# A change to a kernel

A Trainium2 kernel in raw Bass. Each change is traced through the code before it is run; then its result is given, and at the end why.

## The inputs

The reference program's inputs, by name, type and shape:

~~~text
x: float32 [128, 128, 128]
adj: float32 [128, 128]
L0_gnn_Wg0: float32 [128, 128]
L0_gnn_bg0: float32 [128]
L0_gnn_Wg1: float32 [128, 128]
L0_gnn_bg1: float32 [128]
L0_gnn_Wih: float32 [4, 512, 128]
L0_gnn_Whh: float32 [4, 512, 128]
L0_gnn_bih: float32 [4, 512]
L0_gnn_bhh: float32 [4, 512]
L1_gnn_W: float32 [128, 384]
L2_gnn_W1: float32 [256, 128]
L2_gnn_b1: float32 [256]
L2_gnn_g1: float32 [256]
L2_gnn_be1: float32 [256]
L2_gnn_W2: float32 [128, 256]
L2_gnn_b2: float32 [128]
L2_gnn_g2: float32 [128]
L2_gnn_be2: float32 [128]
L3_gnn_W: float32 [3, 128, 128]
L3_gnn_bias: float32 [128]
~~~

## The kernel

This version passes the check below. Parts that the changes do not touch are left out, as marked.

~~~python
from contextlib import ExitStack
import concourse.bass as bass
from concourse import mybir
ALU = mybir.AluOpType
ACT = mybir.ActivationFunctionType
AX = mybir.AxisListType
F32 = mybir.dt.float32
F32R = mybir.dt.float32r
BF16 = mybir.dt.bfloat16
P = 128
EPS = 1e-5
MASKED = -1e30
LANES = 3
LB = 8
LC = LB * P
HALF = LC // 2
GB = 4
GC = GB * P
# ... lines 19 to 154 left out
def wait_if(eng, sem, value):
    if not (isinstance(value, int) and value <= 0):
        eng.wait_ge(sem, value)
def gnn_stack(nc, x_sbd, adj, adjT, Wg0, bg0, Wg1, bg1, WihT, WhhT, bih, bhh, Wqkv, W1T, b1, g1, be1,
              W2T, b2, g2, be2, W3, bias3, out_tbd):
    B = x_sbd.shape[1]
    UNITS = B // LB
    GROUPS = B // GB
# ... lines 163 to 169 left out
    def units_of(lane):
        return (UNITS - lane + LANES - 1) // LANES
    def cycles(order, do):
        for at, (what, n, unit) in enumerate(order):
            do(at, what, n, unit, unit % LANES, unit // LANES)
    def groups(eng, order, do, pairs=2):
        for head in range(2 * pairs):
            for what, part, late in order:
                if head >= late:
                    do(what, part, head - late, (head - late) % 2)
        with eng.Fori(pairs, GROUPS // 2) as i:
            for head in range(2):
                for what, part, late in order:
                    do(what, part, i * 2 + (head - late), (head - late) % 2)
        for head in range(GROUPS, GROUPS + max(late for _, _, late in order)):
            for what, part, late in order:
                if late > head - GROUPS:
                    do(what, part, head - late, (head - late) % 2)
    def late_groups(eng, order, do):
        def head_of(head, at):
            for what, part, late in order:
                if not isinstance(head, int) or 0 <= head - late < GROUPS:
                    do(what, part, head - late, (at - late) % 4)
        warm = 8
        for head in range(warm):
            head_of(head, head)
        with eng.Fori(warm // 4, GROUPS // 4) as i:
            for at in range(4):
                head_of(i * 4 + at, at)
        for head in range(GROUPS, GROUPS + max(late for _, _, late in order)):
            head_of(head, head)
    ctx = ExitStack()
    with ctx:
        def sb(name, cols, dt=F32):
            return ctx.enter_context(nc.sbuf_tensor(name, [P, cols], dt))
        def sem(name):
            return ctx.enter_context(nc.semaphore(name))
        def lane_sems(name):
            return [sem(f"{name}_{s}") for s in range(LANES)]
# ... lines 209 to 212 left out
        banks = ctx.enter_context(nc.psum_tensor("banks", [P, 8, 512], F32))
        xs_all = sb("x_all", B * P)
        consts = sb("consts", 1024)
        mask = sb("mask", GC, BF16)
        ident_bf = sb("ident_bf", P, BF16)
        HOME = {("aggregate", 0): 7, ("attend", 0): 4, ("attend", 1): 4, ("attend", 2): 4, ("attend", 3): 4,
                ("back", 0): 4, ("first", 0): 6, ("first", 1): 5, ("keys", 0): 6, ("probT", 0): 4, ("probT", 1): 4,
                ("probT", 2): 6, ("probT", 3): 5, ("queries", 0): 7, ("turn", 0): 7, ("values", 0): 5}
        def home(what, part=0):
            return banks[:, HOME[(what, part)], :]
        class Area:
            def __init__(self, whole, at=0):
                self.whole, self.at = whole, at
            def take(self, cols):
                self.at += cols
                assert self.at <= self.whole.shape[1], (self.at, self.whole.shape)
                return self.whole[:, self.at - cols:self.at]
        def pair(pool, cols):
            return (pool.take(cols), pool.take(cols))
        def cut(hl, a, b):
# ... lines 233 to 239 stand in the diff
        bn_cols = c.take(16)
        bn_work = c.take(32)
        small = [c.take(6 * LB + 6 * LB) for _ in range(LANES)]
        maxes = c.take(GB * HEADS)
        shift_cols = c.take(2 * GB)
        hat_work = c.take(8)
        ones_sq = c.take(P)
        wqkv = sb("wqkv", 3 * P)[:, :]
        early = ExitStack()
        r = Area(early.enter_context(nc.sbuf_tensor("early_rounded", [P, LANES * 4 * LC + 2 * (7 * 4 + 1) * P + 4 * P],
                                                    F32R)))
        order = list(range(1, LANES)) + [0]
        mid_h = {lane: (pair(r, LC), pair(r, LC)) for lane in order}
        mid_r = [mid_h[lane][0] for lane in range(LANES)]
        h_r = [mid_h[lane][1] for lane in range(LANES)]
# ... lines 255 to 259 left out
        f = Area(early.enter_context(nc.sbuf_tensor("early_scratch", [P, LANES * 9 * HALF + 2 * P], F32)))
        x_in = [f.take(LC) for _ in range(LANES)]
        h_f = [f.take(LC) for _ in range(LANES)]
        gate_all = [f.take(4 * HALF) for _ in range(LANES)]
        gate_f = [[g[:, j * HALF:(j + 1) * HALF] for j in range(4)] for g in gate_all]
        cell_f = [f.take(HALF) for _ in range(LANES)]
        hs_f = [g[O] for g in gate_f]
        adjT_f, wg1_f = f.take(P), f.take(P)
        h1_f = [g[:, 0:LC] for g in gate_all]
        mid2_f = [g[:, LC:2 * LC] for g in gate_all]
        w = Area(xs_all)
# ... lines 271 to 279 left out
            1, 0)))}
        def chunk(n):
            name, (hi, lo), k = CHUNKS[n]
            cols = slice(k * G4, (k + 1) * G4)
            return raw[name][:, cols], hi[:, cols], lo[:, cols]
# ... lines 285 to 295 stand in the diff
        agg_r = [pair(kept_r, GC) for _ in range(2)]
        mid = ExitStack()
        fm = Area(mid.enter_context(nc.sbuf_tensor("attention_scratch", [P, 18 * GC], F32)))
        xg, xT_f = fm.take(GC), fm.take(GC)
        q_f, k_f = fm.take(GC), fm.take(GC)
        prob = [fm.take(2 * HEADS * P) for _ in range(2)]
        probT = [fm.take(HEADS * P) for _ in range(GB)]
        vals = [fm.take(GB * HEADS * DH) for _ in range(2)]
        attT = fm.take(GC)
# ... lines 305 to 314 stand in the diff
        o_f = [f3.take(GC) for _ in range(2)]
        x2_back = [f3.take(GC) for _ in range(2)]
        hid_f = [[y3[u], y4[u]] for u in range(2)]
        late_small = f3.take(2 * 12 * 2 * GB)
        x2_away = nc.dram_tensor("x2_away", [P, B, P], F32, kind="Internal").ap()
        weights_in, lstm_weights_in, lstm_weights_lo = sem("weights_in"), sem("lstm_weights_in"), sem("lstm_weights_lo")
        mask_in, lstm_weights_hi = sem("mask_in"), sem("lstm_weights_hi")
        late_weights_in = sem("late_weights_in")
# ... lines 323 to 346 left out
        def each_batch(ap):
            return ap.unsqueeze(1).broadcast_to([P, LB // 2, P])
        def f32(ap):
            return ap.bitcast(F32)
        def by_batch(ap, n):
            return ap.rearrange("q (b t) -> q b t", b=n)
        def by_time(ap):
            return ap.rearrange("q (h t b) -> q h t b", h=2, b=LB // 2)
        def batch_major(ap, half):
            return ap[:, half * HALF:(half + 1) * HALF].rearrange("q (t b) -> q b t", b=LB // 2)
# ... lines 357 to 360 left out
        def windows(ap, step):
            p, t, half, nw, _ = step
            if half is not None:
                return ap[:, half * HALF:(half + 1) * HALF]
# ... lines 365 to 378 left out
        def bank(which, n):
            return banks[:, 4 * which + n, :]
# ... lines 381 to 385 left out
        def ln_statistics(dve, y, s, nb, work, base, done, negate=False):
# ... lines 387 to 390 left out
            dve.wait_ge(work, base + 1)
            nc.vector.tensor_tensor(d, st[:, :, 1], st[:, :, 4], ALU.subtract)
            nc.vector.scalar_tensor_tensor(out=m2, in0=st[:, :, 2], scalar=P * EPS, in1=st[:, :, 5],
                                           op0=ALU.add, op1=ALU.add).then_inc(work, 1)
            dve.wait_ge(work, base + 2)
            nc.vector.scalar_tensor_tensor(out=q, in0=d, scalar=0.25, in1=d, op0=ALU.mult, op1=ALU.mult)
            nc.vector.scalar_tensor_tensor(out=mean, in0=d, scalar=-0.5 if negate else 0.5, in1=st[:, :, 4],
                                           op0=ALU.mult, op1=ALU.subtract if negate else ALU.add).then_inc(work, 1)
            dve.wait_ge(work, base + 3)
            nc.vector.scalar_tensor_tensor(out=var, in0=m2, scalar=1.0 / P, in1=q,
                                           op0=ALU.mult, op1=ALU.add).then_inc(done, 1)
        def ln_moments(pool, s, nb, work, base, done):
            st, (d, m2, q, mean, var, half) = ln_cols(s, nb)
            pool.wait_ge(work, base + 1)
            nc.gpsimd.tensor_tensor(d, st[:, :, 1], st[:, :, 4], ALU.subtract)
            nc.gpsimd.tensor_tensor(m2, st[:, :, 2], st[:, :, 5], ALU.add).then_inc(work, 1)
            pool.wait_ge(work, base + 2)
            nc.gpsimd.tensor_tensor(half, d, minus_half[:, 0:nb], ALU.mult)
            nc.gpsimd.tensor_scalar(m2, m2, 1.0 / P, EPS, ALU.mult, ALU.add).then_inc(work, 1)
            pool.wait_ge(work, base + 3)
            nc.gpsimd.tensor_tensor(q, half, half, ALU.mult)
            nc.gpsimd.tensor_tensor(mean, half, st[:, :, 4], ALU.subtract).then_inc(work, 1)
            pool.wait_ge(work, base + 4)
            nc.gpsimd.tensor_tensor(var, m2, q, ALU.add).then_inc(done, 1)
# ... lines 415 to 445 left out
        adjk_made = sem("adjk_made")
        late_hi, late_lo = sem("late_hi"), sem("late_lo")
        agg_sums, agg_hi, agg_lo = sem("agg_sums"), sem("agg_hi"), sem("agg_lo")
        w1_sums, first_kept, bn1_done = half_sems("w1_sums"), half_sems("first_kept"), sem("bn1_done")
        bn_work_done, bn_var, bn_rstd = sem("bn_work_done"), sem("bn_var"), sem("bn_rstd")
        hid_kept = sem("hid_kept")
        w2_sums, z_kept, bn2_done = sem("w2_sums"), sem("z_kept"), sem("bn2_done")
# ... lines 453 to 459 stand in the diff
        def heads_of(ap):
            return ap.rearrange("q (h b j) -> q h b j", h=HEADS, b=GB // 2)
        def xcols(g, n=GC):
            if isinstance(g, int):
                return xs_all[:, g * n:(g + 1) * n]
            return xs_all[:, bass.ds(g * n, n)]
        def first_cols(m, g):
            if m == 0:
                return xcols(g)
# ... lines 469 to 474 stand in the diff
        @block.sync
        def _(sp):
            def load(dst, src, sem=weights_in):
                sp.dma_start(dst, src).then_inc(sem, 16)
            def weights_behind(unit):
                if unit == 2:
# ... lines 481 to 484 left out
                    for turn in range(HEADS):
                        cols, at = slice(turn * P, (turn + 1) * P), turn * DH
                        load(raw["adj"][0:P - at, cols], adj[at:P, :], mask_in)
                        if turn:
# ... lines 489 to 493 left out
            load(raw["bg0"], bg0.unsqueeze(0).broadcast_to([P, P]))
            load(raw["bg1"], bg1.unsqueeze(0).broadcast_to([P, P]))
            ORDER = order_of(SP_ORDER)
            def do(at_event, what, n, unit, lane, rr):
                if what == "load":
                    wait_if(sp, norm_work[lane], rr * 5 - 3)
                    sp.dma_start(by_batch(x_in[lane], LB), x_sbd[:, batches_of(unit), :])\
                      .then_inc(x_loaded[lane], 16)
                    weights_behind(unit)
            cycles(ORDER, do)
            for lane in range(1, LANES):
# ... lines 505 to 511 stand in the diff
                sp.dma_start(bn_cols[:, 6 + j:7 + j], v.unsqueeze(1)).then_inc(late_weights_in, 16)
            def rows(g):
                return slice(g * GB, g * GB + GB) if isinstance(g, int) else bass.ds(g * GB, GB)
            def put_away(g):
                sp.wait_ge(x2_kept, g + 1)
                sp.dma_start(x2_away[:, rows(g), :], by_batch(x2_f, GB)).then_inc(x2_stored, 16)
            put_away(0)
            with sp.Fori(1, GROUPS) as g:
                put_away(g)
            def fetch(g, u):
                if isinstance(g, int) and g == 0:
                    sp.wait_ge(x2_stored, 16 * GROUPS)
                    sp.wait_ge(bn1_done, 2 * GROUPS)
                wait_if(sp, y3_made, g - 1)
                sp.dma_start(by_batch(x2_back[u], GB), x2_away[:, rows(g), :]).then_inc(x2_loaded[u], 16)
            def put(g, u):
                sp.wait_ge(out_ready, g + 1)
                sp.dma_start(out_tbd[:, rows(g), :], by_batch(o_f[u], GB)).then_inc(out_stored[u], 16)
            for g in range(6):
                fetch(g, g % 2)
            with sp.Fori(0, GROUPS // 2 - 3) as i:
# ... lines 533 to 535 left out
            for g in range(GROUPS - 6, GROUPS):
                put(g, g % 2)
            for u in range(2):
                sp.wait_ge(out_stored[u], 16 * (GROUPS // 2))
        LATE = 5 + 1 + 6
        @block.gpsimd
        def _(pool):
            nc.gpsimd.memset(ident, 0.0).then_inc(ident_zero, 1)
# ... lines 544 to 548 left out
            nc.gpsimd.affine_select(out=ident, in_=ident, compare_op=ALU.not_equal, fill=1.0, base=0,
                                    pattern=[[-1, P]], channel_multiplier=1).then_inc(ident_one, 1)
# ... lines 551 to 555 left out
            def do(at_event, what, n, unit, lane, rr):
# ... lines 557 to 562 left out
                    ln_rstd(lane, LB).then_inc(rstds[lane], 1)
            cycles(ORDER[:-1], do)
            do_unit = do
            def last_unit():
                cycles(ORDER[-1:], do_unit)
# ... lines 568 to 575 stand in the diff
                        pool.wait_ge(x1_kept[0], 1)
                        for lane in range(LANES):
                            pool.wait_ge(gate_sums[lane], units_of(lane) * NGATE)
                    if isinstance(g, int) and g == 2:
                        for lane in range(LANES):
# ... lines 581 to 590 left out
                if what == "padd":
                    pool.wait_ge(y_made, g + 1)
                    nc.gpsimd.tensor_tensor(y_f, y_f, xcols(g), ALU.add).then_inc(y_sums, 1)
# ... lines 594 to 604 left out
            def split_late_weights():
                for n, (name, (hi, lo)) in enumerate(splits2):
                    pool.wait_ge(late_hi, n + 1)
                    nc.gpsimd.tensor_tensor(lo, raw2[name], f32(hi), ALU.subtract).then_inc(late_lo, 1)
            groups(pool, [("rstd", 0, 4), ("copy", 0, 0), ("padd", 0, 3)], do, pairs=4)
# ... lines 610 to 615 left out
            def do(what, part, g, place):
                pool.wait_ge(late_var, g + 1)
                wait_if(pool, out_ready, g - 5)
                wait_if(pool, x3_kept, min(g - 1, GROUPS) if isinstance(g, int) else g - 1)
                _, _, _, mean, var, rstd = late_cols(place % 2)
                lo = GB if isinstance(g, int) and g >= GROUPS else 0
                hi = GB if isinstance(g, int) and g < 4 else 2 * GB
                nc.gpsimd.tensor_tensor(rstd[:, lo:hi], var[:, lo:hi], minus_half[:, lo:hi], ALU.pow)\
                  .then_inc(late_rstd, 1)
                pool.wait_ge(late_rstd, g + 1)
                if hi == GB:
                    nc.gpsimd.memset(shift_cols[:, (place % 2) * GB:(place % 2) * GB + GB], 0.0).then_inc(shift4, 1)
# ... lines 628 to 640 stand in the diff
                return nc.scalar.activation(dst, src, ACT.Copy)
            act.wait_ge(weights_in, 16 * NCONV)
            for name, (hi, _) in splits:
                copy(hi, raw[name]).then_inc(weights_hi, 1)
            act.wait_ge(rows_zero, 1)
# ... lines 646 to 650 left out
            def weights_high(n):
                act.wait_ge(lstm_weights_in, 16 * NLSTM)
                whole, hi, _ = chunk(n)
                copy(hi, whole).then_inc(lstm_weights_hi, 1)
            ORDER = order_of(ACT_ORDER)
            def do(at_event, what, n, unit, lane, rr):
                if what == "gcn":
                    for half in range(2):
                        cols = slice(half * HALF, (half + 1) * HALF)
                        at = 2 * n + half
                        act.wait_ge(gcn_sums[lane], rr * 8 + at + 1)
                        sums = bank(bank_set(what, n, unit), (0, 2, 0, 2)[n] + half)
                        if n == 0:
                            copy(mid_r[lane][0][:, cols], sums).then_inc(gcn_hi[lane], 1)
                        elif n == 1:
                            nc.scalar.activation(h1_f[lane][:, cols], sums, ACT.Relu).then_inc(gcn_hi[lane], 1)
                        elif n == 2:
                            copy(mid2_f[lane][:, cols], sums).then_inc(gcn_hi[lane], 1)
                        else:
                            nc.scalar.activation(time_major(h_r[lane][0][:, cols]), turned(sums), ACT.Relu)\
                              .then_inc(gcn_hi[lane], 1)
                if what == "gates":
# ... lines 673 to 678 left out
                    for j, gate in enumerate(step[4]):
                        act.wait_ge(gate_sums[lane], rr * NGATE + gate_at[n] + j + 1)
                        at = (step[0] - 1) * 4 + gate
                        nc.scalar.activation(gate_f[lane][gate][:, 0:cols],
                                             bank(bank_set("lstm", n, unit), gate)[:, 0:cols],
                                             ACT.Tanh if gate == G else ACT.Sigmoid,
                                             bias=lstm_bias[:, at:at + 1]).then_inc(gates_open[lane], 1)
# ... lines 686 to 690 left out
            def with_weights(at_event, what, n, unit, lane, rr):
                do(at_event, what, n, unit, lane, rr)
# ... lines 693 to 695 left out
            def do(what, part, g, place):
                if what == "turned":
# ... lines 698 to 701 left out
                    copy(xT_f, home("turn")).then_inc(xT_kept, 1)
                    if isinstance(g, int) and g == 3:
                        act.wait_ge(late_weights_in, 16 * LATE)
                        for name, (hi, _) in splits2:
                            copy(hi, raw2[name]).then_inc(late_hi, 1)
# ... lines 707 to 714 left out
                if what == "values":
# ... lines 716 to 718 left out
                    copy(vals[place], home("values")).then_inc(v_kept, 1)
# ... lines 720 to 731 left out
                if what == "norm":
# ... lines 733 to 736 left out
                    for b in range(GB):
                        ins = nc.scalar.activation(x2_f[:, b * P:(b + 1) * P], y_f[:, b * P:(b + 1) * P], ACT.Identity,
                                                   bias=shift_cols[:, b:b + 1], scale=rstd[:, b:b + 1])
                    ins.then_inc(x2_kept, 1)
                if what == "aggregated":
# ... lines 742 to 744 left out
                    copy(agg_r[place][0], home("aggregate")).then_inc(agg_hi, 1)
                if what == "first":
                    act.wait_ge(w1_sums[part], g + 1)
                    copy(first_cols(part, g), home("first", part)).then_inc(first_kept[part], 1)
            groups(act, [("keys", 0, 1), ("exp", 0, 2), ("queries", 0, 1), ("exp", 1, 2), ("probT", 0, 2),
                          ("values", 0, 1), ("first", 0, 5), ("turned", 0, 0), ("probT", 1, 2), ("probT", 3, 2),
                          ("probT", 2, 2), ("aggregated", 0, 4), ("att", 0, 2), ("first", 1, 5), ("norm", 0, 3)], do, pairs=4)
            act.wait_ge(bn_work_done, 6)
            def hidden(i, u):
                g = i * 2 + u
                wait_if(act, w2_sums, g - 1)
                for m in range(2):
                    nc.scalar.activation(hid_f[u][m], first_cols(m, g), ACT.Relu, bias=bn_work[:, 14 + m:15 + m],
# ... lines 758 to 760 left out
            with act.Fori(1, GROUPS // 2) as i:
# ... lines 762 to 764 left out
            def do(what, part, g, place):
                if what == "scaled":
                    wait_if(act, z_turned, g)
                    nc.scalar.activation(z_f, xcols(g), ACT.Identity, bias=bn_work[:, 14:15],
                                         scale=bn_work[:, 10:11]).then_inc(z_scaled, 1)
                if what == "mixed":
                    act.wait_ge(mixed, g * GB + part + 1)
# ... lines 772 to 781 stand in the diff
                    _, _, _, _, _, rstd = late_cols(place % 2)
                    for b in range(GB):
                        at = (place % 2) * GB + b
                        ins = nc.scalar.activation(o_f[place % 2][:, b * P:(b + 1) * P],
# ... lines 786 to 793 stand in the diff
                dve.wait_ge(rows_zero, 2)
                for row in (0, 32):
                    nc.vector.memset(f32(ones_rows[row:row + 1, :]), 1.0).then_inc(rows_made, 1)
                dve.wait_ge(rows_hi, 5)
                for row, rows, whole in ((64, bias0_rows, raw["bg0"]), (32, bias1_rows, raw["bg1"]),
                                         (32, rowsum_rows, bank(0, 3)[:, 0:P])):
                    nc.vector.tensor_tensor(rows[row:row + 1, :], whole[row:row + 1, :], f32(rows[row:row + 1, :]),
                                            ALU.subtract).then_inc(rows_made, 1)
            def gate_bias():
                dve.wait_ge(lstm_weights_in, 16 * NLSTM)
                nc.vector.tensor_tensor(lstm_bias, bias_parts[:, 0:4 * SKIPS], bias_parts[:, 4 * SKIPS:8 * SKIPS],
                                        ALU.add).then_inc(consts_made, 1)
            def mask_parts():
                dve.wait_ge(mask_in, 16 * 8)
                dve.wait_ge(ident_one, 1)
                nc.vector.tensor_copy(ident_bf[:, :], ident)
                nc.vector.tensor_scalar(mask[:, :], raw["adj"], 0.0, MASKED, ALU.is_equal, ALU.mult)
            def weights_low(n):
                dve.wait_ge(lstm_weights_hi, n + 1)
                whole, hi, lo = chunk(n)
                nc.vector.tensor_tensor(lo, whole, f32(hi), ALU.subtract).then_inc(lstm_weights_lo, 1)
            bias_rows()
            ORDER = order_of(DVE_ORDER)
            def do(at_event, what, n, unit, lane, rr):
                if what == "gcn" and n in (0, 3):
                    for half in range(2):
                        cols = slice(half * HALF, (half + 1) * HALF)
                        at = 2 * n + half
                        dve.wait_ge(gcn_hi[lane], rr * 8 + at + 1)
                        sums = bank(bank_set(what, n, unit), (0, 2, 0, 2)[n] + half)
                        if n == 0:
                            nc.vector.tensor_tensor(mid_r[lane][1][:, cols], sums, f32(mid_r[lane][0][:, cols]),
                                                    ALU.subtract).then_inc(gcn_lo[lane], 1)
                        else:
                            nc.vector.scalar_tensor_tensor(out=time_major(h_r[lane][1][:, cols]),
                                                           in0=turned(sums), scalar=0.0,
                                                           in1=f32(time_major(h_r[lane][0][:, cols])), op0=ALU.max,
                                                           op1=ALU.subtract).then_inc(gcn_lo[lane], 1)
                if what == "cell":
# ... lines 833 to 841 left out
                    else:
# ... lines 843 to 847 left out
                        nc.vector.tensor_tensor(cell, cell, gi, ALU.add).then_inc(cells[lane], 1)
# ... lines 849 to 863 left out
                if what == "residual":
                    for half in range(2):
                        cols = slice(half * HALF, (half + 1) * HALF)
                        dve.wait_ge(h_turned[lane], rr * 2 + half + 1)
                        nc.vector.tensor_tensor(h_f[lane][:, cols], x_in[lane][:, cols],
                                                bank(bank_set(what, n, unit), half), ALU.add)\
# ... lines 870 to 873 left out
                if what == "norm":
                    dve.wait_ge(rstds[lane], rr + 1)
                    ln_apply(xcols(unit, LC), h_f[lane], lane, LB).then_inc(x1_kept[lane], 1)
            def with_weights(at_event, what, n, unit, lane, rr):
                do(at_event, what, n, unit, lane, rr)
                what = "gates" if what == "low" else what
                if (what, n, unit) in CHUNK_BEHIND:
                    weights_low(CHUNK_BEHIND[(what, n, unit)])
                if (what, n, unit) == ("gcn", 1, 1):
                    gate_bias()
                if (what, n, unit) == ("gates", 2, 0):
                    mask_parts()
            cycles(ORDER, with_weights)
            def hat_sums():
                dve.wait_ge(late_weights_in, 16 * LATE)
                dve.wait_ge(adjk_made, 3)
                nc.vector.tensor_tensor(nadj, nadj, ident, ALU.add)
                nc.vector.tensor_tensor(nadjT, nadjT, ident, ALU.add).then_inc(hat_work_done, 1)
                dve.wait_ge(hat_work_done, 1)
                nc.vector.tensor_reduce(out=hat_work[:, 0:1], in_=nadj, axis=AX.X, op=ALU.add)
                nc.vector.tensor_reduce(out=hat_work[:, 1:2], in_=nadjT, axis=AX.X, op=ALU.add)
                nc.vector.tensor_tensor(diag, nadj, ident, ALU.mult).then_inc(hat_work_done, 1)
                dve.wait_ge(hat_work_done, 2)
                nc.vector.tensor_reduce(out=hat_work[:, 2:3], in_=diag, axis=AX.X, op=ALU.add)
                nc.vector.tensor_tensor(hat_work[:, 3:4], hat_work[:, 0:1], hat_work[:, 1:2], ALU.add)\
# ... lines 899 to 902 left out
            def hat_scaled():
                dve.wait_ge(hat_pow, 1)
                nc.vector.tensor_scalar(diag, ident, hat_work[:, 5:6], None, ALU.mult).then_inc(hat_work_done, 1)
                nc.vector.tensor_scalar(nadjT, nadjT, hat_work[:, 5:6], None, ALU.mult).then_inc(hat_work_done, 1)
            def hat_made():
                dve.wait_ge(hat_work_done, 6)
                dve.wait_ge(hat_product, 1)
                nc.vector.tensor_tensor(raw2["hatT"], nadjT, home("aggregate")[:, 0:P], ALU.mult).then_inc(hat_turned, 1)
            def do(what, part, g, place):
                n = GB // 2 * HEADS
                score = banks[:, 0:HEADS, part * 2 * P:(part + 1) * 2 * P].rearrange("q h (b j) -> q h b j", b=GB // 2)
# ... lines 914 to 917 left out
                if what == "sub":
# ... lines 919 to 921 left out
                    nc.vector.tensor_tensor(heads_of(prob[part]), score,
                                            largest.unsqueeze(3).broadcast_to([P, HEADS, GB // 2, P]),
# ... lines 924 to 928 left out
                if what == "sum":
                    dve.wait_ge(exps[part], g + 1)
                    nc.vector.tensor_reduce(out=sums[place][:, part * n:(part + 1) * n].rearrange("q (b h) -> q h b", h=HEADS),
                                            in_=heads_of(prob[part]), axis=AX.X, op=ALU.add).then_inc(summed[part], 1)
                if what == "recip":
                    for half in range(2):
                        dve.wait_ge(summed[half], g + 1)
                    wait_if(dve, y_made, g)
                    nc.vector.reciprocal(rden, sums[place]).then_inc(inverted, 1)
                if what == "add":
# ... lines 939 to 941 left out
                    parts = [ap.rearrange("q (n d) -> q n d", d=DH) for ap in (y_f, home("back"))]
                    nc.vector.tensor_tensor(parts[0], parts[1], rden.unsqueeze(2).broadcast_to([P, GB * HEADS, DH]),
                                            ALU.mult).then_inc(y_made, 1)
                if what == "stats":
                    if isinstance(g, int) and g == 0:
                        for lane in range(LANES):
# ... lines 948 to 951 left out
                if what == "agg_low":
# ... lines 953 to 955 left out
                    nc.vector.tensor_tensor(agg_r[place][1], home("aggregate"), f32(agg_r[place][0]), ALU.subtract)\
                      .then_inc(agg_lo, 1)
                if what == "stats_of":
                    dve.wait_ge(first_kept[part], g + 1)
                    at = part * GROUPS * 6 + g * 6
                    dst = bn1_stats[:, at:at + 6] if isinstance(at, int) else bn1_stats[:, bass.ds(at, 6)]
                    nc.vector.bn_stats(dst, first_cols(part, g)).then_inc(bn1_done, 1)
            groups(dve, [("add", 0, 2), ("stats_of", 0, 5), ("stats_of", 1, 5), ("sum", 0, 1), ("stats", 0, 2),
                          ("sum", 1, 1), ("max", 0, 0), ("max", 1, 0), ("agg_low", 0, 3), ("recip", 0, 1),
                          ("sub", 0, 0), ("sub", 1, 0)], do, pairs=4)
            bn1_v = bn1_stats.rearrange("q (m g k) -> q m g k", m=2, k=6)
            dve.wait_ge(bn1_done, 2 * GROUPS)
# ... lines 968 to 972 left out
            nc.vector.tensor_tensor(bn_work[:, 4:6], mv[:, :, 0], bn_cols[:, 0:2], ALU.add).then_inc(bn_work_done, 1)
            nc.vector.tensor_scalar(bn_work[:, 6:8], mv[:, :, 1], EPS, None, ALU.add).then_inc(bn_var, 1)
# ... lines 975 to 984 left out
            nc.vector.tensor_tensor(bn_work[:, 14:16], bn_work[:, 16:18], bn_cols[:, 4:6], ALU.add)\
              .then_inc(bn_work_done, 1)
            def second_sums(i, u):
# ... lines 988 to 991 left out
                nc.vector.bn_stats(dst, banks[:, 4 + u, :]).then_inc(bn2_done, 1)
                nc.vector.tensor_copy(xcols(g), banks[:, 4 + u, :]).then_inc(z_kept, 1)
            with dve.Fori(0, GROUPS // 2) as i:
                for u in range(2):
                    second_sums(i, u)
            dve.wait_ge(bn2_done, GROUPS)
            nc.vector.bn_aggr(bn_work[:, 0:2], bn2_stats).then_inc(bn_work_done, 1)
            dve.wait_ge(bn_work_done, 7)
            nc.vector.tensor_tensor(bn_work[:, 4:5], bn_work[:, 0:1], bn_cols[:, 6:7], ALU.add)\
              .then_inc(bn_work_done, 1)
            nc.vector.tensor_scalar(bn_work[:, 6:7], bn_work[:, 1:2], EPS, None, ALU.add).then_inc(bn_var, 1)
# ... lines 1003 to 1006 left out
            dve.wait_ge(hid_kept, 2 * GROUPS)
# ... lines 1008 to 1010 left out
            nc.vector.scalar_tensor_tensor(out=bn_work[:, 14:15], in0=bn_work[:, 12:13], scalar=bn_work[:, 10:11],
                                           in1=bn_cols[:, 8:9], op0=ALU.mult, op1=ALU.add).then_inc(bn_work_done, 1)
            def statistics(k, third, fourth, place):
                st, d, m2, mean, var, _ = late_cols(place % 2)
# ... lines 1015 to 1019 left out
                nc.vector.scalar_tensor_tensor(out=m2, in0=st[:, :, 2], scalar=P * EPS, in1=st[:, :, 5],
                                               op0=ALU.add, op1=ALU.add).then_inc(late_work, 1)
                dve.wait_ge(late_work, k * 3 + 2)
                nc.vector.scalar_tensor_tensor(out=var, in0=d, scalar=0.25, in1=d, op0=ALU.mult, op1=ALU.mult)
                if third:
                    nc.vector.scalar_tensor_tensor(out=mean[:, 0:GB], in0=d[:, 0:GB], scalar=0.5, in1=st[:, 0:GB, 4],
                                                   op0=ALU.mult, op1=ALU.add)
# ... lines 1027 to 1031 left out
                nc.vector.tensor_tensor(var, m2, var, ALU.add).then_inc(late_var, 1)
            def add_third(g, place):
                st = late_cols(place % 2)[0]
                dve.wait_ge(z_turned, g + 1)
                wait_if(dve, late_rstd, g - 1)
                wait_if(dve, x3_kept, g - 1)
                dve.wait_ge(x2_loaded[place % 2], (g - place % 2) * 8 + 16)
                nc.vector.tensor_tensor(y3[place % 2], banks[:, 0, :], x2_back[place % 2], ALU.add)\
                  .then_inc(y3_made, 1)
                dve.wait_ge(y3_made, g + 1)
                for b in range(GB):
                    ins = nc.vector.bn_stats(st[:, b, :], y3[place % 2][:, b * P:(b + 1) * P])
# ... lines 1044 to 1052 stand in the diff
                return ins
# ... lines 1054 to 1060 stand in the diff
                                                  y3[place % 2][:, b * P:(b + 1) * P], mean[:, b:b + 1],
                                                  rstd[:, b:b + 1], ALU.subtract, ALU.mult)
                ins.then_inc(x3_kept, 1)
            def late_round(k, at):
                third = not isinstance(k, int) or k < GROUPS
# ... lines 1066 to 1071 left out
                if not isinstance(k, int) or 1 <= k <= GROUPS:
# ... lines 1073 to 1076 left out
            with dve.Fori(2, GROUPS // 4) as i:
                for at in range(4):
                    late_round(i * 4 + at, at)
            for k in range(GROUPS, GROUPS + 4):
                late_round(k, k % 4)
        @block.tensor
        def _(pe):
            def banks_free(event):
# ... lines 1085 to 1087 left out
                lane, rr = unit % LANES, unit // LANES
# ... lines 1089 to 1102 left out
            def do(at_event, what, n, unit, lane, rr):
                banks_of = bank_set(what, n, unit)
                if what == "gcn":
                    for half in range(2):
                        out = bank(banks_of, (0, 2, 0, 2)[n] + half)
                        if half == 0:
# ... lines 1109 to 1111 left out
                        else:
                            pe.wait_ge(gcn_hi[lane], rr * 8 + 2 * (n - 1) + half + 1)
                        if n == 1:
                            pe.wait_ge(gcn_lo[lane], rr * 4 + half + 1)
                        if n == 1:
                            pe.wait_ge(rows_zero, 2)
                            pe.wait_ge(rows_made, 5)
                            pe.matmul(by_batch(out, LB // 2), bias0_rows, each_batch(rowsum_rows), start=True, stop=False)
                            ins = mm3(pe, out, wg0_r, cut(mid_r[lane], half * HALF, (half + 1) * HALF), start=False)
                        else:
                            if n == 2:
                                pe.matmul(by_batch(out, LB // 2), ones_rows, each_batch(bias1_rows), start=True, stop=False)
                            src = (x_in, None, h1_f, mid2_f)[n][lane]
                            moving = wg1_f if n == 2 else adjT_f
                            for b in range(LB // 2):
                                at = half * HALF + b * P
# ... lines 1128 to 1166 left out
            ATTENTION = [("aggregate", 0, 5), ("attend", 1, 3), ("attend", 0, 3), ("attend", 3, 3), ("attend", 2, 3),
# ... lines 1168 to 1172 left out
            def bank_free(what, part, g):
                at = [v[0:2] for v in ATTENTION].index((what, part))
                behind = ATTENTION[at][2]
                for _ in range(10 * len(ATTENTION)):
# ... lines 1177 to 1179 left out
                    user, half, late = ATTENTION[at]
# ... lines 1181 to 1185 left out
                    if user != "attend" or what != "attend" or behind != late:
                        pe.wait_ge(DRAINED[user][half], before + 1)
                    return
            def do(what, part, g, place):
# ... lines 1190 to 1208 left out
                if what == "mask":
                    if isinstance(g, int) and g == 0:
                        banks_free(len(ORDER) + 1)
                    for half in range(2):
                        wait_if(pe, shifted[half], g)
                    pe.sem_inc(scores_free, 1)
                    for turn in range(HEADS):
                        for q in range(HEADS):
                            rows, out = slice(q * DH, (q + 1) * DH), (q + turn) % HEADS * DH
                            pe.matmul(by_batch(banks[out:out + DH, turn, :], GB), ident_bf[rows, rows],
                                      mask[rows, turn * P:(turn + 1) * P].unsqueeze(1).broadcast_to([DH, GB, P]),
                                      start=True, stop=False)
                if what == "scores":
                    pe.wait_ge(k_kept, g + 1)
                    pe.wait_ge(q_kept, g + 1)
                    for b in range(GB):
                        for h in range(HEADS):
                            rows, cols = slice(h * DH, (h + 1) * DH), slice(b * P, (b + 1) * P)
                            ins = pe.matmul(banks[:, h, cols], q_f[rows, cols], k_f[rows, cols], start=False,
                                            stop=b == GB - 1)
                    ins.then_inc(scores, 1)
                if what == "probT":
                    pe.wait_ge(exps[part // 2], g + 1)
                    for h in range(HEADS):
                        ins = pe.transpose(home(what, part)[:, h * P:(h + 1) * P],
                                           heads_of(prob[part // 2])[:, h, part % 2, :], ident)
                    ins.then_inc(prob_turned[part], 1)
                if what == "attend":
                    pe.wait_ge(v_kept, g + 1)
                    pe.wait_ge(probT_kept[part], g + 1)
                    for h in range(HEADS):
                        rows, of = slice(h * DH, (h + 1) * DH), (part * HEADS + h) * DH
                        ins = pe.matmul(banks[rows, HOME[(what, part)], part * P:(part + 1) * P],
                                        vals[place][:, of:of + DH], probT[part][:, h * P:(h + 1) * P],
                                        start=True, stop=True)
                    ins.then_inc(attended[part], 1)
                if what == "back":
                    pe.wait_ge(att_kept, g + 1)
                    for b in range(GB):
                        ins = pe.transpose(home(what)[:, b * P:(b + 1) * P], attT[:, b * P:(b + 1) * P], ident)
                    ins.then_inc(att_turned, 1)
                if what == "aggregate":
# ... lines 1251 to 1255 left out
                    for b in range(GB):
                        ins = pe.matmul(home(what)[:, b * P:(b + 1) * P], x2_f[:, b * P:(b + 1) * P], raw2["hatT"],
                                        start=True, stop=True)
                    ins.then_inc(agg_sums, 1)
                if what == "first":
# ... lines 1261 to 1263 left out
                    mm3(pe, home(what, part), cut(w1_r, part * P, (part + 1) * P), agg_r[place])\
                      .then_inc(w1_sums[part], 1)
            groups(pe, ATTENTION, do, pairs=4)
            pe.wait_ge(bn1_done, 2 * GROUPS)
            def second_layer(i, u):
                g = i * 2 + u
                wait_if(pe, z_kept, g - 1)
                for m in range(2):
                    pe.wait_ge(hid_kept, g * 2 + m + 1)
                    ins = pe.matmul(banks[:, 4 + u, :], raw2["w2"][:, m * P:(m + 1) * P], hid_f[u][m], start=m == 0,
# ... lines 1274 to 1277 left out
            with pe.Fori(1, GROUPS // 2) as i:
                for u in range(2):
                    second_layer(i, u)
            pe.wait_ge(bn2_done, GROUPS)
            pe.wait_ge(z_kept, GROUPS)
            def do(what, part, g, place):
                if what == "turn":
                    pe.wait_ge(z_scaled, g + 1)
                    wait_if(pe, y3_made, g)
# ... lines 1287 to 1313 stand in the diff
           L1_gnn_W, L2_gnn_W1, L2_gnn_b1, L2_gnn_g1, L2_gnn_be1, L2_gnn_W2, L2_gnn_b2, L2_gnn_g2, L2_gnn_be2,
           L3_gnn_W, L3_gnn_bias):
    import numpy as np
    import concourse.bacc as bacc
    from concourse.bass_utils import run_bass_kernel_spmd
# ... lines 1319 to 1322 left out
    laid = {
# ... lines 1324 to 1333 left out
        'W3': np.asarray(L3_gnn_W).transpose(1, 0, 2).reshape(P, -1), 'bias3': L3_gnn_bias,
# ... lines 1335 to 1337 left out
    for name in _INS:
        a = np.ascontiguousarray(laid[name])
        arrays[f"in_{name}_dram"] = a
        args.append(nc.dram_tensor(f"in_{name}_dram", a.shape, mybir.dt.from_np(a.dtype), kind="ExternalInput").ap())
    shape = laid['x'].shape
    args.append(nc.dram_tensor("out_dram", shape, F32, kind="ExternalOutput").ap())
# ... lines 1344 to 1346 left out
~~~

## The check

Each version is built for the chip and then run in the instruction-level simulator with its race detector on. The run must end, and the outputs must be finite and agree with the reference within bounds. A version can fail by a data race, a semaphore race, a deadlock, NaN or inf, wrong values, a read of memory that it has not written, or a refusal by the build. The simulator fills memory that was never written with NaN and refuses most reads of bytes that still belong to an earlier tile.

## Change 1, to the kernel above

~~~diff
--- before.py
+++ after.py
@@ -233,7 +233,6 @@
             return (hl[0][:, a:b], hl[1][:, a:b])
         c = Area(consts)
         ident = c.take(P)
-        out_bias = c.take(1)
         lstm_bias = c.take(SKIPS * 4)
         bias_parts = c.take(2 * SKIPS * 4)
         minus_half = c.take(2 * LB)
@@ -285,11 +284,12 @@
         early.close()
         kept_r = Area(sb("kept_rounded", 4 * GC + 2 * 2 * P, F32R))
         w1_r = pair(kept_r, 2 * P)
-        assert kept_r.whole.shape[1] + 14 * P <= (LANES - 1) * 4 * LC
-        kept = Area(sb("kept_scratch", 14 * P + GROUPS * 18))
+        assert kept_r.whole.shape[1] + 15 * P <= (LANES - 1) * 4 * LC
+        kept = Area(sb("kept_scratch", 15 * P + GROUPS * 18))
         raw2 = {"w1": kept.take(2 * P), "w2": kept.take(2 * P), "w3": kept.take(3 * P), "hatT": kept.take(P),
                 "adjk": kept.take(3 * P)}
         nadj, nadjT, diag = kept.take(P), kept.take(P), kept.take(P)
+        out_bias = kept.take(P)
         splits2 = [("w1", w1_r)]
         bn1_stats = kept.take(GROUPS * 2 * 6)
         bn2_stats = kept.take(GROUPS * 6)
@@ -305,10 +305,11 @@
         rden, sums = fm.take(GB * HEADS), [fm.take(GB * HEADS) for _ in range(2)]
         y_f, x2_f = fm.take(GC), fm.take(GC)
         mid.close()
-        f3 = Area(sb("late_scratch", 21 * GC))
+        f3 = Area(sb("late_scratch", 24 * GC))
         first_all = sb("first_all", B * P)
         mix_f = [f3.take(GB * 3 * P) for _ in range(2)]
-        z_f, oT_f = f3.take(GC), f3.take(GC)
+        z_f = f3.take(GC)
+        rest_f = [f3.take(GC) for _ in range(4)]
         y3 = [f3.take(GC) for _ in range(2)]
         y4 = [f3.take(GC) for _ in range(2)]
         x3_f = [f3.take(GC) for _ in range(4)]
@@ -453,7 +454,7 @@
         z_scaled, z_turned, y3_made, y4_made = sem("z_scaled"), sem("z_turned"), sem("y3_made"), sem("y4_made")
         late_work, late_var, late_rstd, shift4 = sem("late_work"), sem("late_var"), sem("late_rstd"), sem("shift4")
         x3_kept, mixed, mixes_kept = sem("x3_kept"), sem("mixed"), sem("mixes_kept")
-        w3_sums, w3_kept, o_turned = sem("w3_sums"), sem("w3_kept"), sem("o_turned")
+        w3_sums, biased = sem("w3_sums"), sem("biased")
         x2_stored, x2_loaded = sem("x2_stored"), [sem(f"x2_loaded_{u}") for u in range(2)]
         out_ready, out_stored = sem("out_ready"), [sem(f"out_stored_{u}") for u in range(2)]
         NCONV, NLSTM = 5, 4
@@ -469,6 +470,14 @@
             if isinstance(g, int):
                 return first_all[:, g * GC:(g + 1) * GC]
             return first_all[:, bass.ds(g * GC, GC)]
+        NB = P // 2
+        BLOCK = {(2, 0): 0, (0, 0): 1, (2, 1): 2, (1, 0): 3, (0, 1): 4, (1, 1): 5}
+        def adj_block(k, half):
+            return raw2["adjk"][:, BLOCK[k, half] * NB:(BLOCK[k, half] + 1) * NB]
+        def mix_part(ap, k):
+            blocks = ap.rearrange("q (n t) -> q n t", t=NB)
+            first, second = BLOCK[k, 0], BLOCK[k, 1]
+            return blocks[:, first:second + 1:second - first, :]
         def batches_of(unit):
             return slice(unit * LB, (unit + 1) * LB)
         block = ctx.enter_context(nc.Block())
@@ -505,7 +514,7 @@
                 sp.wait_ge(gate_sums[lane], units_of(lane) * NGATE)
             for dst, src in ((raw2["w1"], W1T), (raw2["w2"], W2T), (raw2["w3"], W3), (nadj, adj), (nadjT, adjT)):
                 sp.dma_start(dst, src).then_inc(late_weights_in, 16)
-            sp.dma_start(out_bias, bias3.unsqueeze(1)).then_inc(late_weights_in, 16)
+            sp.dma_start(out_bias, bias3.unsqueeze(0).broadcast_to([P, P])).then_inc(late_weights_in, 16)
             for j, v in enumerate((b1, g1, be1)):
                 sp.dma_start(bn_cols[:, 2 * j:2 * j + 2], v).then_inc(late_weights_in, 16)
             for j, v in enumerate((b2, g2, be2)):
@@ -568,8 +577,10 @@
             def mix_masks():
                 pool.wait_ge(late_weights_in, 16 * LATE)
                 for k, (comp, sign) in enumerate(((ALU.is_equal, 1), (ALU.is_gt, 1), (ALU.is_gt, -1))):
-                    nc.gpsimd.affine_select(out=raw2["adjk"][:, k * P:(k + 1) * P], in_=nadjT, compare_op=comp, fill=0.0,
-                                            base=0, pattern=[[-sign, P]], channel_multiplier=sign).then_inc(adjk_made, 1)
+                    for half in range(2):
+                        nc.gpsimd.affine_select(out=adj_block(k, half), in_=nadjT[:, half * NB:(half + 1) * NB],
+                                                compare_op=comp, fill=0.0, base=-sign * half * NB, pattern=[[-sign, NB]],
+                                                channel_multiplier=sign).then_inc(adjk_made, 1)
             def do(what, part, g, place):
                 if what == "copy":
                     if isinstance(g, int) and g == 0:
@@ -628,13 +639,23 @@
                 else:
                     nc.gpsimd.tensor_tensor(shift_cols[:, (place % 2) * GB:(place % 2) * GB + GB],
                                             mean[:, GB:2 * GB], rstd[:, GB:2 * GB], ALU.mult).then_inc(shift4, 1)
+            def add_bias(g, place):
+                pool.wait_ge(x3_kept, g + 1)
+                wait_if(pool, y4_made, g - 3)
+                nc.gpsimd.tensor_tensor(by_batch(rest_f[place], GB), by_batch(x3_f[place], GB),
+                                        out_bias.unsqueeze(1).broadcast_to([P, GB, P]), ALU.add).then_inc(biased, 1)
             for head in range(8):
                 do("rstds", 0, head, head % 4)
+                if head:
+                    add_bias(head - 1, (head - 1) % 4)
             with pool.Fori(2, GROUPS // 4) as i:
                 for at in range(4):
                     do("rstds", 0, i * 4 + at, at)
+                    add_bias(i * 4 + (at - 1), (at - 1) % 4)
             for head in range(GROUPS, GROUPS + 4):
                 do("rstds", 0, head, head % 4)
+                if head == GROUPS:
+                    add_bias(GROUPS - 1, (GROUPS - 1) % 4)
         @block.scalar
         def _(act):
             def copy(dst, src):
@@ -772,10 +793,6 @@
                     wait_if(act, w3_sums, g - 1)
                     at = part * 3 * P
                     copy(mix_f[place % 2][:, at:at + 3 * P], banks[:, 2 + part, 0:3 * P]).then_inc(mixes_kept, 1)
-                if what == "sums":
-                    act.wait_ge(w3_sums, g + 1)
-                    wait_if(act, o_turned, g)
-                    nc.scalar.activation(oT_f, banks[:, 1, :], ACT.Identity, bias=out_bias).then_inc(w3_kept, 1)
                 if what == "norm":
                     act.wait_ge(shift4, g + 5)
                     wait_if(act, out_stored[place % 2], (g - place % 2) * 8)
@@ -786,8 +803,8 @@
                                                    y4[place % 2][:, b * P:(b + 1) * P], ACT.Identity,
                                                    bias=shift_cols[:, at:at + 1], scale=rstd[:, GB + b:GB + b + 1])
                     ins.then_inc(out_ready, 1)
-            late_groups(act, [("norm", 0, 6), ("sums", 0, 4), ("scaled", 0, 0), ("mixed", 0, 3), ("mixed", 1, 3), ("mixed", 2, 3),
-                              ("mixed", 3, 3)], do)
+            late_groups(act, [("mixed", 3, 4), ("scaled", 0, 0), ("mixed", 0, 3), ("mixed", 1, 3), ("mixed", 2, 3),
+                              ("norm", 0, 6)], do)
         @block.vector
         def _(dve):
             def bias_rows():
@@ -886,7 +903,7 @@
             cycles(ORDER, with_weights)
             def hat_sums():
                 dve.wait_ge(late_weights_in, 16 * LATE)
-                dve.wait_ge(adjk_made, 3)
+                dve.wait_ge(adjk_made, 6)
                 nc.vector.tensor_tensor(nadj, nadj, ident, ALU.add)
                 nc.vector.tensor_tensor(nadjT, nadjT, ident, ALU.add).then_inc(hat_work_done, 1)
                 dve.wait_ge(hat_work_done, 1)
@@ -1044,9 +1061,11 @@
                 return ins
             def add_fourth(g, place):
                 st = late_cols(place % 2)[0]
-                dve.wait_ge(o_turned, g + 1)
+                dve.wait_ge(w3_sums, g + 1)
+                dve.wait_ge(biased, g + 1)
                 wait_if(dve, out_ready, g - 1)
-                nc.vector.tensor_tensor(y4[place % 2], banks[:, 6, :], x3_f[place], ALU.add).then_inc(y4_made, 1)
+                nc.vector.tensor_tensor(y4[place % 2], banks[:, (1, 6)[place % 2], :], rest_f[place], ALU.add)\
+                  .then_inc(y4_made, 1)
                 dve.wait_ge(y4_made, g + 1)
                 for b in range(GB):
                     ins = nc.vector.bn_stats(st[:, GB + b, :], y4[place % 2][:, b * P:(b + 1) * P])
@@ -1054,7 +1073,7 @@
             def norm_third(g, place):
                 _, _, _, mean, _, rstd = late_cols(place % 2)
                 dve.wait_ge(late_rstd, g + 1)
-                wait_if(dve, y4_made, g - 3)
+                wait_if(dve, biased, g - 3)
                 wait_if(dve, mixed, (g - 3) * GB)
                 for b in range(GB):
                     ins = nc.vector.tensor_scalar(x3_f[place][:, b * P:(b + 1) * P],
@@ -1287,27 +1306,27 @@
                     for b in range(GB):
                         ins = pe.transpose(banks[:, 0, b * P:(b + 1) * P], z_f[:, b * P:(b + 1) * P], ident)
                     ins.then_inc(z_turned, 1)
-                if what == "mix":
+                if what == "upper":
                     pe.wait_ge(x3_kept, g + 1)
                     wait_if(pe, mixes_kept, (g - 1) * GB + part + 1)
-                    pe.matmul(banks[:, 2 + part, 0:3 * P], x3_f[place][:, part * P:(part + 1) * P], raw2["adjk"],
-                              start=True, stop=True).then_inc(mixed, 1)
+                    pe.matmul(banks[:, 2 + part, 0:4 * NB], x3_f[place][0:NB, part * P:(part + 1) * P],
+                              raw2["adjk"][0:NB, 0:4 * NB], start=True, stop=False)
+                if what == "lower":
+                    for at, fresh in ((4 * NB, True), (2 * NB, False)):
+                        ins = pe.matmul(banks[:, 2 + part, at:at + 2 * NB], x3_f[place][NB:P, part * P:(part + 1) * P],
+                                        raw2["adjk"][NB:P, at:at + 2 * NB], start=fresh, stop=True)
+                    ins.then_inc(mixed, 1)
                 if what == "sums":
-                    pe.wait_ge(mixes_kept, g * GB + GB)
-                    wait_if(pe, w3_kept, g)
-                    mixes = mix_f[place % 2].rearrange("q (b k t) -> q b k t", b=GB, k=3)
-                    for k in range(3):
-                        ins = pe.matmul(by_batch(banks[:, 1, :], GB), raw2["w3"][:, k * P:(k + 1) * P],
-                                        mixes[:, :, k, :], start=k == 0, stop=k == 2)
+                    wait_if(pe, y4_made, g - 1)
+                    for b in range(GB):
+                        pe.wait_ge(mixes_kept, g * GB + b + 1)
+                        mix = mix_f[place % 2][:, b * 3 * P:(b + 1) * 3 * P]
+                        for k in range(3):
+                            ins = pe.matmul(banks[:, (1, 6)[place % 2], b * P:(b + 1) * P], mix_part(mix, k),
+                                            raw2["w3"][:, k * P:(k + 1) * P], start=k == 0, stop=k == 2)
                     ins.then_inc(w3_sums, 1)
-                if what == "back":
-                    pe.wait_ge(w3_kept, g + 1)
-                    wait_if(pe, y4_made, g)
-                    for b in range(GB):
-                        ins = pe.transpose(banks[:, 6, b * P:(b + 1) * P], oT_f[:, b * P:(b + 1) * P], ident)
-                    ins.then_inc(o_turned, 1)
-            late_groups(pe, [("sums", 0, 4), ("mix", 0, 3), ("mix", 1, 3), ("mix", 2, 3), ("mix", 3, 3), ("back", 0, 4),
-                             ("turn", 0, 0)], do)
+            late_groups(pe, [("upper", 0, 3), ("lower", 3, 4), ("upper", 1, 3), ("lower", 0, 3), ("upper", 2, 3), ("lower", 1, 3),
+                             ("upper", 3, 3), ("lower", 2, 3), ("sums", 0, 4), ("turn", 0, 0)], do)
 _INS = ['x', 'adj', 'adjT', 'Wg0', 'bg0', 'Wg1', 'bg1', 'WihT', 'WhhT', 'bih', 'bhh', 'Wqkv', 'W1T', 'b1', 'g1', 'be1',
         'W2T', 'b2', 'g2', 'be2', 'W3', 'bias3']
 def kernel(x, adj, L0_gnn_Wg0, L0_gnn_bg0, L0_gnn_Wg1, L0_gnn_bg1, L0_gnn_Wih, L0_gnn_Whh, L0_gnn_bih, L0_gnn_bhh,
~~~

### Trace

1. The diff, in order.
 - `out_bias` moves from one column of `consts` to P columns of `kept_scratch`, which grows to 15P.
 - `late_scratch` grows to 24 GC; `oT_f` goes and four `rest_f` buffers arrive.
 - Semaphores `w3_kept` and `o_turned` go; `biased` arrives.
 - `adjk` is stored as six 64-column blocks through `BLOCK` and `adj_block`; `mix_part` picks the blocks of one k from a mix.
 - The bias DMA broadcasts to `[P, P]`.
 - `mix_masks` issues six selects, and `hat_sums` waits for 6.
 - GpSimd gains `add_bias`, which writes `rest_f`.
 - ScalarE loses "sums" and its order changes.
 - `add_fourth` reads bank 1 or 6 plus `rest_f`; `norm_third` waits on `biased`.
 - TensorE replaces "mix" by "upper" and "lower" on banks 2 to 5, rewrites "sums" onto banks 1 and 6, and drops "back".

2. Area sums. `f3` takes 6 GC (mix), 1 (z), 4 (rest), 2+2 (y3, y4), 4 (x3), 2 (o) and 2 (x2_back). That is 23 GC plus 192 columns, inside 24 GC. `kept_r` is 2048+512 = 2560; adding 1920 gives 4480, within 2·4·1024 = 8192. The total of SBUF depends on B, which is 128; `kept_scratch` and `late_scratch` together grow by 6.5 KiB per partition.

3. Bias bytes: who writes `out_bias` before its read? The DMA `sp.dma_start(out_bias, bias3.unsqueeze(0).broadcast_to([P, P]))` increments `late_weights_in`. `LATE` is 5+1+6 = 12, and the count of DMAs has not changed. GpSimd waits `16 * LATE` in `mix_masks`, and the late rounds follow on that queue, assuming its unprinted call. DVE waits for it too before it can make `x3_kept`, on which `add_bias` waits. Both inputs are SBUF, legal for GpSimd.

4. Masks. The select value is `-sign*half*64 + sign*p - sign*t'`, that is sign·(p−t) for t = half·64+t'. k=0 keeps p=t, k=1 keeps p>t, k=2 keeps t>p. This matches the old three selects. Six increments meet `adjk_made` 6.

5. Does the block split cover every nonzero? Rows 0 to 63 need (2,0), (0,0), (2,1), (1,0), which are blocks 0 to 3: columns 0:256, the "upper" range. Rows 64 to 127 need (2,1), (1,0), (0,1), (1,1), which are blocks 2 to 5: columns 128:384, the "lower" range. `mix_part` picks 1,4 for k=0, 3,5 for k=1 and 0,2 for k=2. The geometry holds. Columns 128:256 need both halves added.

6. Operand orientation in "sums". `mix_part(mix, k)` is [feature, 2, 64], stationary; W3 is moving with 128 columns. The output is [t, out feature], the layout that the transpose used to give. Per b, k=0 starts and k=1,2 accumulate before the next b starts, so a clear of the bank between b values touches only the bits of finished data. This one is sound.

7. Accumulation of one part, g=0, part=0, bank 2. The "upper" matmul is `start=True, stop=False` on columns 0:256, all 128 output partitions. It clears the bits of the bank, writes U and sets bits on 0:256.
 Next on bank 2 comes "lower", `for at, fresh in ((4 * NB, True), (2 * NB, False))`.
 First trip: at=256, start=True, columns 256:384. The Trainium skill's PSUM page says that a `first_mm` matmul clears the written bits of the whole 2 KiB bank on the quadrants written, whichever columns it writes. Bits of 0:256 become clear; data stays.
 Second trip: at=128, start=False, columns 128:256. The bits are clear there, so the matmul overwrites with L instead of forming U+L.
 Could anything reset those bits between? Nothing stands between the two trips on TensorE, and other engines do not change bits. The upper half's share of blocks 2 and 3 is lost.

8. Does the same happen for the other parts and trips? Part 1: upper(1), lower(0), upper(2), lower(1); only bank 3 matters, and the same two trips run. Part 3 puts "lower" at lateness 4, in the next round, with the same inner order. Head 8 in the Fori and the last heads use identical code. So every part of every group loses the share.

9. Size of the error. Block 2 is k=2, t≥64, whose sum over s<64 vanishes. Block 3 is k=1, t<64, whose sum over 0<=t<s<64 vanishes. These are adjacency products of normalised values, multiplied by W3 and summed into y4. The result stays finite, since U and L are finite, but is far from a rounding difference.

10. Row tiles: may upper and lower of one bank run together? The skill warns that different row tiles must not write one bank at once. Between upper(0) on bank 2 and lower(0) stands upper(1) on bank 3, which uses the same row tile as upper(0) and so follows it there. lower(3) comes a round later, behind lower(2), sums and turn. For bank 2, the overlap needs lower(0) to start before upper(0) has drained while upper(1) still streams; the skill gives no exact bound, and this stays a lesser doubt.

11. Semaphores of the pipeline. `mixed` rises in order 4g+1 to 4g+4, since lower(3, g) is issued before lower(0, g+1). ScalarE takes part 3 of g at the head of round g+4, and "sums" waits there for 4g+4: satisfied. `upper` waits (g−1)·4+part+1, the prior copy of that bank. "sums" at g waits y4_made g−1, so y4 of g−2 has left its bank of the pair.

12. `rest_f` lifetime: `add_bias(g)` waits y4_made g−3, so y4 of g−4 has read the slot. `x3_f` rewrite waits biased g−3 and mixed 4(g−3), hence groups up to g−4. In Fori i=2, at=0, `add_bias(7, 3)` follows `add_bias(6)` of the unrolled head; the tail does GROUPS−1. Count is whole. ScalarE norm waits shift4 g+5, made by round g+4 of GpSimd, before round g+6. No cycle appears in the printed lines.

13. Weighing. Bias, masks, slots and waits close. Step 7 rests on the two trips of "lower", which are in issue order on one engine: the fresh start at 256:384 drops the bits that the add at 128:256 relies on. No wait or race is involved, so the expected first failure is finite wrong output values; the row-tile doubt of step 10 ranks well below.

Verdict before the run: it gives wrong values (chance of passing: 7 in 100).

### Result

The version was refused by the build.

~~~text
AssertionError: matmul: the stationary operand (lhsT) lowers to [[12288, 128], [192, 2], [1, 64]], which must be a [K, M] pattern with exactly one free dimension (got 3 dims including the partition dim); slice or rearrange lhsT so its free dims merge (the compiler back end: "RHS AP can only have one free dimension")
  line 1328, in _: late_groups(pe, [("upper", 0, 3), ("lower", 3, 4), ("upper", 1, 3), ("lower", 0, 3), ("upper", 2, 3), ("lower", 1, 3),
  line 195, in late_groups: head_of(head, head)
  line 192, in head_of: do(what, part, head - late, (at - late) % 4)
  line 1325, in do: ins = pe.matmul(banks[:, (1, 6)[place % 2], b * P:(b + 1) * P], mix_part(mix, k),
~~~

## Trying a fix

The message refuses a stationary operand `[[12288, 128], [192, 2], [1, 64]]`: 12288 is the 24·512-column row of `late_scratch`, and 192 is the distance from block 1 to block 4, which `mix_part(mix, 0)` picks. Two 64-column runs 192 apart cannot merge into one free dimension. k=1 and k=2 step 128 and fail alike. The change's `mix_part` set this off; step 6 passed it. A repair can use one run per matmul: one block per half, written to output partitions `half * NB` onward. This keeps `BLOCK` and the single copy of each part. Step 7's separate loss also stands: in "lower", the `start=True` at 256 clears the bits before the add at 128, so the add has to come first.

~~~diff
--- before.py
+++ after.py
@@ -475,8 +475,6 @@
         def adj_block(k, half):
             return raw2["adjk"][:, BLOCK[k, half] * NB:(BLOCK[k, half] + 1) * NB]
-        def mix_part(ap, k):
-            blocks = ap.rearrange("q (n t) -> q n t", t=NB)
-            first, second = BLOCK[k, 0], BLOCK[k, 1]
-            return blocks[:, first:second + 1:second - first, :]
+        def mix_part(ap, k, half):
+            return ap[:, BLOCK[k, half] * NB:(BLOCK[k, half] + 1) * NB]
         def batches_of(unit):
             return slice(unit * LB, (unit + 1) * LB)
@@ -1313,5 +1311,5 @@
                               raw2["adjk"][0:NB, 0:4 * NB], start=True, stop=False)
                 if what == "lower":
-                    for at, fresh in ((4 * NB, True), (2 * NB, False)):
+                    for at, fresh in ((2 * NB, False), (4 * NB, True)):
                         ins = pe.matmul(banks[:, 2 + part, at:at + 2 * NB], x3_f[place][NB:P, part * P:(part + 1) * P],
                                         raw2["adjk"][NB:P, at:at + 2 * NB], start=fresh, stop=True)
@@ -1322,7 +1320,9 @@
                         pe.wait_ge(mixes_kept, g * GB + b + 1)
                         mix = mix_f[place % 2][:, b * 3 * P:(b + 1) * 3 * P]
-                        for k in range(3):
-                            ins = pe.matmul(banks[:, (1, 6)[place % 2], b * P:(b + 1) * P], mix_part(mix, k),
-                                            raw2["w3"][:, k * P:(k + 1) * P], start=k == 0, stop=k == 2)
+                        for half in range(2):
+                            out = banks[half * NB:(half + 1) * NB, (1, 6)[place % 2], b * P:(b + 1) * P]
+                            for k in range(3):
+                                ins = pe.matmul(out, mix_part(mix, k, half), raw2["w3"][:, k * P:(k + 1) * P],
+                                                start=k == 0, stop=k == 2)
                     ins.then_inc(w3_sums, 1)
             late_groups(pe, [("upper", 0, 3), ("lower", 3, 4), ("upper", 1, 3), ("lower", 0, 3), ("upper", 2, 3), ("lower", 1, 3),
~~~

Each stationary slice is now 64 adjacent columns, and its output has 64 partitions starting at 0 or 64. The three k products of one half run together, so the next start clears only the bits of finished sums. In "lower", the shared columns are added while their bits are still set; the later clear leaves the data. `w3_sums` still rises once per group. The remaining risks are the spacing of the row tiles on one bank and waits in left-out lines; both look smaller than the faults cured. Chance of passing: 80 in 100.

The patched version failed with a data race.

~~~text
PsumBankConflict: PSUM bank conflict (core 0): PE WRITE(banks) and the earlier PE WRITE(banks) both use PSUM bank 2, partitions 0-31, and nothing orders them: the earlier instruction is PE instruction #6591 and engine PE is only synchronized with PE instructions through #6586. PSUM collision: two Tensor Engine matmuls from different row tiles (stationary operands at SBUF partitions 0 and 64, tiling mode 64x128) write the same PSUM bank quadrant (partitions 0-127 and 0-127) without ordering. The PE array runs different row tiles of one tiling mode concurrently; on trn2 this is NRT error 1004 (PSUM_COLLISION) at 4 or more fp32 columns per matmul and silently wrong sums at 1-2 columns. Order the two with a semaphore wait, or put them on different banks. (neuron-cc's scheduler fences such pairs, in a pass concourse does not run; Tile serializes the accesses to each PSUM bank.)
[cut]
~~~

### A second try, on top of the first

The first fault is gone: the stationary slices now build. The run stops at a collision that they hid, doubted in step 10. "upper" takes its stationary operand from partitions 0 to 63 of `x3_f`, "lower" from 64 to 127, and for one part both write all 128 partitions of bank `2 + part`. PE instruction #6591 is likely "upper" of part 0 on bank 2; PE is synchronized only through #6586. The "upper" of the next part on another bank is only spacing, since row tiles run concurrently, and `mixed` rises only after "lower". The next group's "upper" is ordered by `mixes_kept`. A repair can make "lower" wait for its own "upper": a semaphore raised by each "upper" in issue order, awaited at `g * GB + part + 1`. The listing is cut after this conflict.

~~~diff
--- before.py
+++ after.py
@@ -455,5 +455,5 @@
         late_work, late_var, late_rstd, shift4 = sem("late_work"), sem("late_var"), sem("late_rstd"), sem("shift4")
         x3_kept, mixed, mixes_kept = sem("x3_kept"), sem("mixed"), sem("mixes_kept")
-        w3_sums, biased = sem("w3_sums"), sem("biased")
+        w3_sums, biased, upper_sums = sem("w3_sums"), sem("biased"), sem("upper_sums")
         x2_stored, x2_loaded = sem("x2_stored"), [sem(f"x2_loaded_{u}") for u in range(2)]
         out_ready, out_stored = sem("out_ready"), [sem(f"out_stored_{u}") for u in range(2)]
@@ -1309,6 +1309,7 @@
                     wait_if(pe, mixes_kept, (g - 1) * GB + part + 1)
                     pe.matmul(banks[:, 2 + part, 0:4 * NB], x3_f[place][0:NB, part * P:(part + 1) * P],
-                              raw2["adjk"][0:NB, 0:4 * NB], start=True, stop=False)
+                              raw2["adjk"][0:NB, 0:4 * NB], start=True, stop=False).then_inc(upper_sums, 1)
                 if what == "lower":
+                    pe.wait_ge(upper_sums, g * GB + part + 1)
                     for at, fresh in ((2 * NB, False), (4 * NB, True)):
                         ins = pe.matmul(banks[:, 2 + part, at:at + 2 * NB], x3_f[place][NB:P, part * P:(part + 1) * P],
~~~

Uppers are issued by group and then by part, so the awaited count is reached exactly by the matching "upper"; later increments follow the counted ones on the same engine. "lower" always stands behind its "upper" in the queue, part 3 one round later, so the wait cannot deadlock. The change freed two semaphores and added one, so this one restores the old total. What remains is a fault beyond the stopped point, in left-out late waits or in the values. Chance of passing: 84 in 100.

The patched version passed the check.

The passing run confirms that the wait orders the two row tiles of a bank. The patch cures the fault; it was not run on a chip. It gives up the 128-column stationary operand, which was two runs of 64 and so never built: "sums" issues six matmuls per b where the change had three. Laying out each k contiguously in `adjk` is another place, but with the halves in order the four blocks that "upper" needs would no longer be one run. No run tested the swap in "lower" alone, and "the add has to come first" is too strong: `start=False` on both, with `stop=True` only on the second, would serve too.

## Why change 1 failed

The first message states the deciding rule for lhsT. The old kernel used a strided `mixes[:, :, k, :]` as the moving operand, with `raw2["w3"]` stationary; the change swapped the roles.

The second rule is the Trainium skill's: different row tiles may not write one PSUM bank at once, and software has to order them. The old "mix" was one matmul over all 128 rows per bank, so it had no such pair.

On a chip. The build refuses this version, so no program exists and nothing reaches a chip.

The trace in hindsight. Step 6 went wrong. It wrote down "`mix_part(mix, k)` is [feature, 2, 64], stationary" and ended with "This one is sound", checking layout and accumulation but not whether a stationary operand may have two free dimensions. The removed lines had the strided view in the moving position only.

The fault of step 7 follows from the skill's PSUM page, but no run showed it: the build stopped first, and the first try had already swapped the two trips. In the patched version the add on 128:256 comes before the start on 256:384, which then clears bits on which no later add relies.

Step 10 left the row tiles as a lesser doubt and looked for spacing, although the skill leaves their synchronisation to software. The failing code had no wait between `upper` and `lower` of a bank, and the race detector refused exactly that; the patched version has `pe.wait_ge(upper_sums, g * GB + part + 1)`. Step 13 ranked value faults first, with operand legality left unchecked, and its claim that the waits close was false for this pair.

To carry over. When a change swaps the operands of a matmul, lower the new stationary view to its step and count pairs and check that its free dimensions merge into one; a block-permuted layout that suits the moving side may not. When it also splits a matmul by rows, look for a wait or an explicit drain between the row tiles of one tiling mode that share a PSUM bank and quadrant, or put them on different banks; a matmul on another bank in between is not a wait.
